# A change to a kernel

A Trainium2 kernel in raw Bass. Each change is traced through the code before it is run; then its result is given, and at the end why.

## The inputs

From the reference program:

~~~python
kernel_name = 'mk_xattn_seq_d4_seqx_r4_5b8101'
~~~

The reference program's inputs, by name, type and shape:

~~~text
x: float32 [32, 128, 256]
ctx_1024: float32 [32, 128, 256]
mask_SxS2_ik0: int32 [128, 128]
mask_Bx1x1xS2_if1: int32 [32, 1, 1, 128]
L0_xattn_Wq1: float32 [16, 256, 16]
L0_xattn_Wk1: float32 [16, 256, 16]
L0_xattn_Wv1: float32 [16, 256, 16]
L0_xattn_Wq2: float32 [16, 256, 16]
L0_xattn_Wk2: float32 [16, 256, 16]
L0_xattn_Wv2: float32 [16, 256, 16]
L0_xattn_ln1_g: float32 [256]
L0_xattn_ln1_b: float32 [256]
L0_xattn_ln2_g: float32 [256]
L0_xattn_ln2_b: float32 [256]
L0_xattn_ln3_g: float32 [256]
L0_xattn_ln3_b: float32 [256]
L0_xattn_fc1_w: float32 [256, 256]
L0_xattn_fc1_b: float32 [256]
L0_xattn_fc2_w: float32 [256, 256]
L0_xattn_fc2_b: float32 [256]
L1_xattn_self_wq: float32 [256, 256]
L1_xattn_self_bq: float32 [256]
L1_xattn_self_wk: float32 [256, 256]
L1_xattn_self_bk: float32 [256]
L1_xattn_self_wv: float32 [256, 256]
L1_xattn_self_bv: float32 [256]
L1_xattn_self_wo: float32 [256, 256]
L1_xattn_self_bo: float32 [256]
L1_xattn_cross_wq: float32 [256, 256]
L1_xattn_cross_bq: float32 [256]
L1_xattn_cross_wk: float32 [256, 256]
L1_xattn_cross_bk: float32 [256]
L1_xattn_cross_wv: float32 [256, 256]
L1_xattn_cross_bv: float32 [256]
L1_xattn_cross_wo: float32 [256, 256]
L1_xattn_cross_bo: float32 [256]
L1_xattn_ff_w1: float32 [256, 1024]
L1_xattn_ff_b1: float32 [1024]
L1_xattn_ff_w2: float32 [1024, 256]
L1_xattn_ff_b2: float32 [256]
L1_xattn_n1_g: float32 [256]
L1_xattn_n1_b: float32 [256]
L1_xattn_n2_g: float32 [256]
L1_xattn_n2_b: float32 [256]
L1_xattn_n3_g: float32 [256]
L1_xattn_n3_b: float32 [256]
L2_xattn_Wq: float32 [256, 1024]
L2_xattn_bq: float32 [1024]
L2_xattn_Wk: float32 [256, 1024]
L2_xattn_bk: float32 [1024]
L2_xattn_Wv: float32 [256, 1024]
L2_xattn_bv: float32 [1024]
L2_xattn_Wo: float32 [1024, 256]
L2_xattn_bo: float32 [256]
L2_xattn_gamma: float32 [256]
L2_xattn_beta: float32 [256]
L3_xattn_W_qkv: float32 [768, 256]
L3_xattn_b_qkv: float32 [768]
L3_xattn_W_o: float32 [256, 256]
L3_xattn_b_o: float32 [256]
L3_xattn_ln_gamma: float32 [256]
L3_xattn_ln_beta: float32 [256]
~~~

## The kernel

This version passes the check below. Parts that the changes do not touch are left out, as marked.

~~~python
from contextlib import ExitStack
import numpy as np
import concourse.bass as bass
from concourse import mybir
ALU = mybir.AluOpType
# ... lines 6 to 11 stand in the diff
BATCH, SEQ, D, HEADS = 32, 128, 256, 16
KC = D // P
DK, DK2 = 16, 64
FF0, FF1 = 256, 1024
STREAMS = 4
ROUNDS = BATCH // STREAMS
ATTS = 6
HU = HEADS // 2
UNITS = ATTS * STREAMS * 2
BIG = 2.0 ** 100
EPS = 1e-5
WIDE = 4
MASKED_BY_LENGTH = (0, 1)
WEIGHTS = [("q0", D), ("k0", D), ("v0", D), ("q1", D), ("k1", D), ("v1", D), ("f0", FF0), ("g0", D),
           ("q2", D), ("k2", D), ("v2", D), ("o2", D), ("q3", D), ("k3", D), ("v3", D), ("o3", D),
           ("f1", FF1), ("g1", D), ("q4", HEADS * DK2), ("k4", HEADS * DK2), ("v4", HEADS * DK2), ("o4", D),
# ... lines 28 to 37 stand in the diff
    at, out = 0, {}
    for name, n in parts:
        out[name] = at
        at += width(n)
    return out, at
W_AT, W_COLS = {}, 0
for _name, _n in WEIGHTS:
    W_AT[_name] = W_COLS
# ... lines 46 to 52 stand in the diff
XT_AFTER = [None, ("att", 0), ("att", 1), ("ff", 1), ("att", 2), ("att", 3), ("ff", 3), ("att", 4)]
XT_FOR_ATT = [0, 1, 3, 4, 6, 7]
def make_order():
    extra = {}
    def put(step, slot, *item):
        extra.setdefault((step, slot), []).append(item)
# ... lines 59 to 90 left out
ORDER = make_order()
# ... lines 92 to 97 left out
    for it in ORDER:
# ... lines 99 to 104 left out
    after = {("ff", 1): "o2", ("att", 2): "o3", ("ff", 3): "o4", ("att", 4): "o5", ("att", 1): "g0", ("att", 3): "g1"}
    return [(after[n[:2]], n[2]) for n in norms() if n[:2] in after], after
INDEX = {
    "tile": [it for it in ORDER if it[0] in BY_ACT | BY_DVE],
    "tile_act": [it for it in ORDER if it[0] in BY_ACT],
    "tile_dve": [it for it in ORDER if it[0] in BY_DVE],
    "unit": [it[1] for it in ORDER if it[0] == "S"],
    "half": [it[1:] for it in ORDER if it[0] == "PV"],
    "ctx": [it[1] for it in ORDER if it[0] == "PV" and it[2] == 1 and (it[1] % 2 == 1 or unit(it[1])[0] == WIDE)],
    "e1": [it[1:] for it in ORDER if it[0] == "E1"],
    "residual": [it[1:3] for it in ORDER if it[0] == "E1" and it[1] in (0, 1)],
# ... lines 116 to 121 stand in the diff
}
COUNT = {k: len(v) for k, v in INDEX.items()}
AT = {k: {key: i for i, key in enumerate(v)} for k, v in INDEX.items()}
XB_AFTER = xb_pieces()[1]
def build(nc, x, ctx_in, mask_ss, mask_bs, weights, col_bias, row_vec, consts, out):
    with ExitStack() as stack:
        def sb(name, shape, dt=F32):
            return stack.enter_context(nc.sbuf_tensor(name, shape, dt))
        def sem(name):
            return stack.enter_context(nc.semaphore(name))
        W = sb("W", [P, W_COLS])
        RV = sb("RV", [P, ROW_COLS])
        CB = sb("CB", [P, CB_COLS])
        ident = sb("ident", [P, P])
        ident_b = sb("ident_b", [P, P], BF16)
        causal_b = sb("causal_b", [P, P], BF16)
# ... lines 138 to 145 stand in the diff
        per_pair = lambda name, shape, dt=F32: [sb(f"{name}{i}", shape, dt) for i in range(2)]
        x_in, c_in = per_stream("x_in", [P, D]), per_stream("c_in", [P, D])
# ... lines 148 to 155 stand in the diff
        LB = [v[0:HU, 2 * D:2 * D + HU * P // 2].bitcast(BF16) for v in V64]
        q0 = per_pair("q0_", [P, 2, HU])
        rsum = per_pair("rsum", [P, HEADS])
        Pr = per_pair("Pr", [P, HU * P])
        PT = per_pair("PT", [P, 4 * P])
        nmax = per_pair("nmax", [P, HU])
        wsum, wrec = per_pair("wsum", [P, HU]), per_pair("wrec", [P, HU])
        stats, mv, rstd, xc = sb("stats", [P, 6]), sb("mv", [P, 2]), per_pair("rstd", [P, 1]), sb("xc", [P, D])
        ne, cnt, crec, lval, lrow = (sb("ne", [HU, P]), sb("cnt", [HU, 1]), sb("crec", [HU, 1]), sb("lval", [HU, 1]),
                                     sb("lrow", [HU, P], BF16))
        absmax = sb("absmax", [P, 1])
        ps = lambda name, n: stack.enter_context(nc.psum_tensor(name, [P, n], F32))
        SC = [ps("SC0", 1024), ps("SC1", 1024)]
        OTp = ps("OTp", 512)
        M = [ps(f"M{i}", 512) for i in range(3)]
        w_in = {name: sem(f"w_{name}") for name, _ in WEIGHTS}
        rows_in, rows_late_in, cols_in, consts_in, masks_in = (sem("rows_in"), sem("rows_late_in"), sem("cols_in"),
                                                               sem("consts_in"), sem("masks_in"))
        m_loaded, mask_done = [sem(f"m_loaded{s}") for s in range(STREAMS)], sem("mask_done")
        x_loaded, c_loaded, stored = ([sem(f"x_loaded{s}") for s in range(STREAMS)],
                                      [sem(f"c_loaded{s}") for s in range(STREAMS)],
                                      [sem(f"stored{s}") for s in range(STREAMS)])
        ready_dve, ready_act = sem("ready_dve"), sem("ready_act")
        cols_scaled = sem("cols_scaled")
        scores = sem("scores")
        context = sem("context")
        tile_full = sem("tile_full")
        tile_act = sem("tile_act")
        tile_dve = sem("tile_dve")
# ... lines 185 to 190 stand in the diff
        recip_done, recip_masked = sem("recip_done"), sem("recip_masked")
        summed, stats_done, var_done, eps_done, centred, normed = (sem("summed"), sem("stats_done"), sem("var_done"),
                                                         sem("eps_done"), sem("centred"), sem("normed"))
        rstd_done, xb_half, xb_done = sem("rstd_done"), sem("xb_half"), sem("xb_done")
        abs0, seen0_done, abs1, seen1_done, cm_done = (sem("abs0"), sem("seen0_done"), sem("abs1"), sem("seen1_done"),
                                                       sem("cm_done"))
        wide_sum, wide_rec, wide_norm = sem("wide_sum"), sem("wide_rec"), sem("wide_norm")
        def weight(name, k, a, b):
            n = dict(WEIGHTS)[name]
# ... lines 200 to 206 stand in the diff
            def wait_nth(s, kind, i):
                assert s in from_one
                eng.wait_ge(s, r * COUNT[kind] + (max(i + 1, 0) + 1))
# ... lines 210 to 215 stand in the diff
        @block.sync
        def _(sp):
# ... lines 218 to 232 stand in the diff
            for s in range(1, STREAMS):
                load(0, s)
            early = ROW_AT[ROWS[ROWS_EARLY][0]]
            sp.dma_start(RV[:, 0:early], row_vec[0:1, 0:early].to_broadcast([P, early])).then_inc(rows_in, 16)
            sp.dma_start(CB[:, :], col_bias[:, :]).then_inc(cols_in, 16)
            sp.dma_start(PT[0][:, 0:P].bitcast(I32), mask_ss[:, :]).then_inc(masks_in, 16)
            for name, _n in WEIGHTS[3:8]:
                load_weight(name)
            sp.dma_start(RV[:, early:ROW_COLS],
                         row_vec[0:1, early:ROW_COLS].to_broadcast([P, ROW_COLS - early])).then_inc(rows_late_in, 16)
            for name, _n in WEIGHTS[8:]:
# ... lines 244 to 256 stand in the diff
                    store(r - 1, s)
            for s in range(STREAMS):
                store(ROUNDS - 1, s)
            for s in range(STREAMS):
                sp.wait_ge(stored[s], 16 * ROUNDS + 16)
        @block.tensor
        def _(pe):
            pe.wait_ge(ready_act, 1)
            pe.wait_ge(ready_dve, 1)
            with pe.Fori(0, ROUNDS) as r:
                wait, wait_nth = waiter(pe, r)
                def free_tile(it):
                    i = AT["tile"][it]
                    if i >= len(M):
                        old = INDEX["tile"][i - len(M)]
                        if old[0] in BY_ACT:
                            wait(tile_act, "tile_act", old)
                        else:
                            wait(tile_dve, "tile_dve", old)
                    else:
                        wait_nth(tile_act, "tile_act", -1)
                        wait_nth(tile_dve, "tile_dve", -1)
                def product(dst, lhsTs, rhss):
                    for k, (a, b) in enumerate(zip(lhsTs, rhss)):
                        last = pe.matmul(dst, a, b, start=(k == 0), stop=(k == len(lhsTs) - 1))
                    return last
                def turn(dst, src, n):
                    for i in range(n):
                        last = pe.transpose(dst[:, i * P:(i + 1) * P], src[:, i * P:(i + 1) * P], ident[:, :])
                    return last
                def by_weight(it, name, src, tiles, first=0):
                    pe.wait_ge(w_in[name], 16)
                    for j in range(tiles):
                        m = (first + j) * P
                        last = product(tile_of(it)[:, j * P:(j + 1) * P],
# ... lines 292 to 298 left out
                for it in ORDER:
# ... lines 300 to 302 left out
                    if kind == "XT":
                        j, s = it[1:]
                        if j == 0:
                            pe.wait_ge(x_loaded[s], r * 16 + 16)
                            src = x_in[s]
                        else:
                            wait(normed, "norm", (*XT_AFTER[j], s))
                            src = X[s]
# ... lines 311 to 319 left out
                    elif kind in ("K", "V"):
                        _, a, s, c = it
                        if a in (0, 2):
                            wait(tile_act, "tile_act", ("XT", XT_FOR_ATT[a], s))
                            src = XT[s]
                        elif a == 1:
                            wait(tile_act, "tile_act", ("CM", s))
                            src = CmT[s % 2]
                        else:
                            wait(tile_act, "tile_act", ("CT", s))
                            src = CT[s]
# ... lines 331 to 334 left out
                    elif kind == "Q":
                        _, a, s, c = it
                        wait(tile_act, "tile_act", ("XT", XT_FOR_ATT[a], s))
                        by_weight(it, f"q{a}", XT[s], 4 if a == WIDE else 2, 4 * c)
                    elif kind == "L":
                        _, a, s, c = it
                        wait(q0_done, "q0", (a, s))
                        wait(tile_dve, "tile_dve", ("K", a, s, 0))
                        pe.matmul(tile_of(it)[0:HU, 0:P], q0[s % 2][:, c, :], KTp[s % 2][:, c * P:(c + 1) * P],
                                  start=True, stop=True).then_inc(tile_full, 1)
                    elif kind == "S":
                        n = it[1]
                        a, s, c = unit(n)
                        wait_nth(probs, "unit", n - 2)
                        q, k, sc = QT[s % 2], KT[s % 2], SC[c]
                        if a == WIDE:
                            wait(tile_act, "tile_act", ("Q", a, s, c))
                            wait(tile_dve, "tile_dve", ("K", a, s, c))
                            for j in range(HU):
                                rows, cols = 64 * (j % 2), (4 * c + j // 2) * P
                                at = (4 * (j % 2) + j // 2) * P
                                last = pe.matmul(sc[:, at:at + P], q[rows:rows + 64, cols:cols + P],
                                                 k[rows:rows + 64, cols:cols + P], start=True, stop=True,
# ... lines 358 to 380 stand in the diff
                        _, n, u = it
                        if unit(n)[0] == WIDE:
                            wait(wide_norm, "wide", n)
                        else:
                            wait(probs, "unit", n)
                        turn(tile_of(it), Pr[n % 2][:, u * 512:(u + 1) * 512], 4).then_inc(tile_full, 1)
                    elif kind == "PV":
                        _, n, u = it
                        a, s, c = unit(n)
                        wait(tile_act, "tile_act", ("T", n, u))
                        if c == 0 and u == 0 or a == WIDE:
                            if n == 0:
                                wait_nth(context_out, "ctx", -1)
                            else:
                                before = [m for m in INDEX["ctx"] if m < n][-1]
                                wait(context_out, "ctx", before)
                        if n % 2 == 0 and u == 0 or a == WIDE:
                            wait(tile_dve, "tile_dve", ("V", a, s, c if a == WIDE else 0))
                        for e in range(4):
                            rhs = PT[u][:, e * P:(e + 1) * P]
                            if a == WIDE:
                                h = HU * c + 2 * e + u
                                last = pe.matmul(OTp[64 * u:64 * u + 64, e * P:(e + 1) * P],
                                                 V64[s % 2][:, h * DK2:(h + 1) * DK2],
                                                 rhs, start=True, stop=True, skip_group_check=True)
                            else:
                                h = HU * c + 4 * u + e
                                cols = (2 * c + u) * P
                                last = pe.matmul(OTp[32 * e:32 * e + 32, cols:cols + P], V16[s % 2][:, h, :], rhs,
                                                 start=True, stop=True, skip_group_check=True)
                        last.then_inc(context, 1)
                    elif kind == "E1":
                        _, a, s, _c = it
                        wait(context_out, "ctx", 8 * a + 2 * s + 1)
                        turn(tile_of(it), OT[s % 2], 4).then_inc(tile_full, 1)
                    elif kind == "E2":
                        _, a, s, _c = it
                        wait(tile_dve, "tile_dve", ("E1", a, s, 0))
                        turn(tile_of(it), O[s % 2], KC).then_inc(tile_full, 1)
                    elif kind == "E3":
                        _, a, s, _c = it
                        if a == WIDE:
                            wait(context_out, "ctx", 8 * a + 2 * s + 1)
                            by_tokens(it, f"o{a}", OT[s % 2], D, chunks=HEADS * DK2 // P)
                        else:
                            wait(tile_act, "tile_act", ("E2", a, s, 0))
                            by_tokens(it, f"o{a}", OnT[s % 2], D)
                    elif kind == "F1":
                        _, a, s, c = it
                        wait(tile_act, "tile_act", ("XT", 2 if a == 1 else 5, s))
                        if a == 1:
                            by_weight(it, "f0", XT[s], FF0 // P)
                        else:
                            by_weight(it, "f1", XT[s], 4, 4 * c)
                    elif kind == "F2":
                        _, a, s, _c = it
                        wait(tile_act, "tile_act", ("F1", a, s, 0 if a == 1 else 1))
# ... lines 438 to 444 stand in the diff
            act.sem_inc(tile_act, 1)
            act.sem_inc(probs, 1)
            act.sem_inc(context_out, 1)
            act.wait_ge(ready_dve, 1)
            act.wait_ge(cols_in, 16)
            act.wait_ge(cols_scaled, 1)
            with act.Fori(0, ROUNDS) as r:
                wait, wait_nth = waiter(act, r)
                for it in ORDER:
# ... lines 454 to 456 left out
                    if kind == "XT":
                        s = it[2]
                        act.activation(XT[s][:, :], tile_of(it)[:, 0:D], ACT.Copy).then_inc(tile_act, 1)
                    elif kind == "CT":
                        act.activation(CT[it[1]][:, :], tile_of(it)[:, 0:D], ACT.Copy).then_inc(tile_act, 1)
                    elif kind == "CM":
                        act.activation(CmT[it[1] % 2], tile_of(it)[:, 0:D], ACT.Copy).then_inc(tile_act, 1)
                    elif kind == "E2":
                        act.activation(OnT[it[2] % 2][:, :], tile_of(it)[:, 0:D], ACT.Copy).then_inc(tile_act, 1)
# ... lines 466 to 480 stand in the diff
                            b = CB_AT["f0" if a == 1 else "f1"] + 4 * c + j
                            last = act.activation(QT[s % 2][:, (4 * c + j) * P:(4 * c + j + 1) * P],
                                                  tile_of(it)[:, j * P:(j + 1) * P], ACT.Relu if a == 1 else ACT.Gelu,
                                                  bias=CB[:, b:b + 1])
                        last.then_inc(tile_act, 1)
                    elif kind == "A":
                        n = it[1]
                        wait(maxima, "unit", n)
                        for h in range(HU):
                            last = act.activation(Pr[n % 2][:, h * P:(h + 1) * P], SC[n % 2][:, h * P:(h + 1) * P],
                                                  ACT.Exp, bias=nmax[n % 2][:, h:h + 1])
                        last.then_inc(probs, 1)
                    elif kind == "T":
                        act.activation(PT[it[2]][:, :], tile_of(it)[:, :], ACT.Copy).then_inc(tile_act, 1)
                    elif kind == "PV" and it[2] == 1 and it[1] in AT["ctx"]:
# ... lines 496 to 512 stand in the diff
            dve.tensor_scalar(mask_ss_b[:, :], PT[0][:, 0:P].bitcast(I32), 0.0, -BIG, ALU.is_equal, ALU.mult)
            for i in range(2):
                dve.memset(V16[i][:, :, DK:DK + 1], 1.0)
                last = dve.memset(V16[i][:, :, DK + 1:32], 0.0)
            last.then_inc(ready_dve, 1)
            dve.sem_inc(tile_dve, 1)
            dve.wait_ge(rows_in, 16)
            dve.wait_ge(cols_in, 16)
            for name, n in COLUMN_BIASES:
                if name[0] == "q":
                    b = CB[:, CB_AT[name]:CB_AT[name] + n // P]
                    last = dve.tensor_scalar(b, b, float(width(int(name[1]))) ** -0.5, None, ALU.mult)
            last.then_inc(cols_scaled, 1)
            with dve.Fori(0, ROUNDS) as r:
                wait, wait_nth = waiter(dve, r)
                def norm(what, a, s):
# ... lines 529 to 531 left out
                    value = dve.to_reg(r * COUNT["norm"] + (AT["norm"][key] + 1))
# ... lines 533 to 538 left out
                    dve.scalar_tensor_tensor(out=xc[:, :], in0=y[:, :], scalar=mv[:, 0:1], in1=row(name + "g"),
                                             op0=ALU.subtract, op1=ALU.mult).then_inc(centred, 1)
# ... lines 541 to 544 left out
                    dve.scalar_tensor_tensor(out=X[s][:, :], in0=xc[:, :], scalar=rstd[i][:, 0:1],
                                             in1=row(name + "b"), op0=ALU.mult, op1=ALU.add).then_inc(normed, 1)
                for it in ORDER:
# ... lines 548 to 550 left out
                    if kind == "XT" and it[1] == 0:
                        s = it[2]
                        dve.wait_ge(x_loaded[s], r * 16 + 16)
                        dve.tensor_reduce(absmax[:, :], x_in[s][:, :], AX_X, ALU.max,
                                          apply_absolute_value=True).then_inc(abs0, 1)
# ... lines 556 to 596 stand in the diff
                            if a in (0, 1):
                                last = dve.tensor_copy(dst, src)
                            else:
                                if a == 2 and s == 0:
                                    dve.wait_ge(rows_late_in, 16)
                                last = dve.tensor_tensor(dst, src, row(f"v{a}").rearrange("p (h d) -> p h d", d=DK),
                                                         ALU.add)
                        last.then_inc(tile_dve, 1)
                    elif kind == "L":
                        _, a, s, c = it
                        key = (a, s, c)
                        dve.tensor_scalar(ne[:, :], tile_of(it)[0:HU, 0:P], 0.0, None, ALU.not_equal).then_inc(tile_dve, 1)
                        wait(tile_dve, "tile_dve", it)
                        dve.tensor_reduce(cnt[:, :], ne[:, :], AX_X, ALU.add).then_inc(len_cnt, 1)
                        wait(len_cnt, "length", key)
                        dve.reciprocal(crec[:, :], cnt[:, :]).then_inc(len_rec, 1)
                        wait(len_rec, "length", key)
                        dve.tensor_scalar(lval[:, :], crec[:, :], cnt[:, 0:1], -BIG, ALU.mult, ALU.mult).then_inc(len_val, 1)
                        wait(len_val, "length", key)
                        dve.tensor_scalar(lrow[:, :], iota[:, :], cnt[:, 0:1], lval[:, 0:1], ALU.is_ge,
# ... lines 617 to 623 stand in the diff
                        wait(scores, "unit", n)
                        i = n % 2
                        dve.tensor_reduce(nmax[i][:, :], SC[i][:, :].rearrange("p (h t) -> p h t", t=P), AX_X, ALU.max,
                                          negate=True).then_inc(maxima, 1)
                    elif kind == "A" and unit(it[1])[0] == WIDE:
                        n = it[1]
                        i = n % 2
                        wait(probs, "unit", n)
                        dve.tensor_reduce(wsum[i][:, :], Pr[i][:, :].rearrange("p (h t) -> p h t", t=P), AX_X,
                                          ALU.add).then_inc(wide_sum, 1)
                        wait(wide_sum, "wide", n)
                        dve.reciprocal(wrec[i][:, :], wsum[i][:, :]).then_inc(wide_rec, 1)
                    elif kind == "E1":
                        _, a, s, _c = it
# ... lines 638 to 654 left out
                            wait(tile_dve, "tile_dve", it)
# ... lines 656 to 669 left out
                    elif kind == "E3":
                        _, a, s, _c = it
                        wait(xb_done, "xb", (f"o{a}", s))
                        dve.tensor_tensor(O[s % 2][:, :], tile_of(it)[:, 0:D], XB[s][:, :], ALU.add).then_inc(tile_dve, 1)
                        wait(tile_dve, "tile_dve", it)
                        norm("att", a, s)
                    elif kind == "F2":
                        _, a, s, _c = it
                        wait(xb_done, "xb", ("g0" if a == 1 else "g1", s))
                        if a == 1:
                            dve.scalar_tensor_tensor(out=O[s % 2][:, :], in0=tile_of(it)[:, 0:D], scalar=seen0[s][:, 0:1],
                                                     in1=XB[s][:, :], op0=ALU.mult, op1=ALU.add).then_inc(tile_dve, 1)
                        else:
                            dve.tensor_tensor(O[s % 2][:, :], tile_of(it)[:, 0:D], XB[s][:, :],
                                              ALU.add).then_inc(tile_dve, 1)
                        wait(tile_dve, "tile_dve", it)
                        norm("ff", a, s)
        @block.gpsimd
# ... lines 688 to 693 stand in the diff
                    key = (what, a, s)
                    i = AT["norm"][key] % 2
                    wait(eps_done, "norm", key)
                    pool.tensor_tensor(rstd[i][:, :], rstd[i][:, :], half[:, :], ALU.pow).then_inc(rstd_done, 1)
                    if (what, a) not in XB_AFTER:
# ... lines 699 to 701 left out
                    if name == "g0":
                        pool.tensor_tensor(XB[s][:, :], row("g0"), seen0[s][:, 0:1].to_broadcast([P, D]),
                                           ALU.mult).then_inc(xb_half, 1)
                        wait(xb_half, "stream", s)
                        pool.tensor_tensor(XB[s][:, :], XB[s][:, :], X[s][:, :], ALU.add).then_inc(xb_done, 1)
                    else:
                        if name == "o2" and s == 0:
                            pool.wait_ge(rows_late_in, 16)
                        pool.tensor_tensor(XB[s][:, :], X[s][:, :], row(name), ALU.add).then_inc(xb_done, 1)
                for it in ORDER:
                    kind = it[0]
                    if kind == "A" and unit(it[1])[0] == WIDE:
                        n = it[1]
                        i = n % 2
                        wait(wide_rec, "wide", n)
# ... lines 717 to 722 stand in the diff
                        after_norm("att", it[1], it[2])
                    elif kind == "F2":
                        after_norm("ff", it[1], it[2])
def shape_constants():
    c = np.zeros((P, C_COLS), np.float32)
    p = np.arange(P)[:, None]
    t = np.arange(P)[None, :]
    c[:, C_AT["ident"]:][:, :P] = p == t
    c[:, C_AT["causal"]:][:, :P] = np.where(t > p, -BIG, 0.0)
# ... lines 732 to 738 stand in the diff
    from concourse.bass_utils import run_bass_kernel_spmd as run
    v = {k: np.asarray(a) for k, a in inputs.items()}
    heads_last = lambda w: np.ascontiguousarray(np.transpose(w, (1, 0, 2)).reshape(D, -1))
    L0, L1, L2, L3 = "L0_xattn_", "L1_xattn_", "L2_xattn_", "L3_xattn_"
    qkv = v[L3 + "W_qkv"]
    w = {
# ... lines 745 to 747 left out
        "q2": v[L1 + "self_wq"], "k2": v[L1 + "self_wk"], "v2": v[L1 + "self_wv"], "o2": v[L1 + "self_wo"],
        "q3": v[L1 + "cross_wq"], "k3": v[L1 + "cross_wk"], "v3": v[L1 + "cross_wv"], "o3": v[L1 + "cross_wo"],
        "f1": v[L1 + "ff_w1"], "g1": v[L1 + "ff_w2"],
        "q4": v[L2 + "Wq"], "k4": v[L2 + "Wk"], "v4": v[L2 + "Wv"], "o4": v[L2 + "Wo"],
        "q5": qkv[:D].T, "k5": qkv[D:2 * D].T, "v5": qkv[2 * D:].T, "o5": v[L3 + "W_o"].T,
# ... lines 753 to 765 stand in the diff
    arrays["col_bias"] = np.ascontiguousarray(
        np.concatenate([cb[name].reshape(-1, P).T for name, _ in COLUMN_BIASES], axis=1))
    arrays["row_vec"] = np.ascontiguousarray(np.concatenate([rows[name] for name, _ in ROWS])[None, :])
    arrays["consts"] = shape_constants()
    arrays["x"] = np.ascontiguousarray(v["x"])
    arrays["ctx_in"] = np.ascontiguousarray(v["ctx_1024"])
# ... lines 772 to 780 left out
~~~

## The check

Each version is built for the chip and then run in the instruction-level simulator with its race detector on. The run must end, and the outputs must be finite and agree with the reference within bounds. A version can fail by a data race, a semaphore race, a deadlock, NaN or inf, wrong values, a read of memory that it has not written, or a refusal by the build. The simulator fills memory that was never written with NaN and refuses most reads of bytes that still belong to an earlier tile. The race detector takes semaphore waits and drains, with what follows from them, as order. Queue order serves between TensorE's matmuls and transposes, except in the row-tile case below; on another engine it does not order a compute instruction's write after an earlier compute instruction's read, whatever the distance. It also counts as data races, when nothing orders them, two engines on one PSUM bank and 32-partition quadrant, reads included; two matmuls from different row tiles of one tiling mode into one bank and quadrant; and two Pool instructions in which different Q7 cores both read or both write the same 16 partitions, the cores being counted from each operand's start partition. A wait on an engine's compute instruction covers its earlier compute instructions. Most reads of SBUF or PSUM bytes last written under another tensor's name are refused, padding included.

## Change 1, to the kernel above

~~~diff
--- before.py
+++ after.py
@@ -6,6 +6,7 @@
 ACT = mybir.ActivationFunctionType
 AX_X = mybir.AxisListType.X
 F32 = mybir.dt.float32
+F32R = mybir.dt.float32r
 BF16 = mybir.dt.bfloat16
 I32 = mybir.dt.int32
 P = 128
@@ -28,10 +29,10 @@
            ("q5", D), ("k5", D), ("v5", D), ("o5", D)]
 W_ROWS = {"g1": FF1, "o4": HEADS * DK2}
 COLUMN_BIASES = [("f0", FF0), ("q2", D), ("k2", D), ("q3", D), ("k3", D), ("f1", FF1),
-                 ("q4", HEADS * DK2), ("k4", HEADS * DK2), ("q5", D), ("k5", D)]
+                 ("q4", HEADS * DK2), ("k4", HEADS * DK2), ("v4", HEADS * DK2), ("q5", D), ("k5", D)]
 ROWS = [("ln0g", D), ("ln0b", D), ("ln1g", D), ("ln1b", D), ("lnfg", D), ("lnfb", D), ("g0", D),
         ("v2", D), ("o2", D), ("ln2g", D), ("ln2b", D), ("v3", D), ("o3", D), ("ln3g", D), ("ln3b", D),
-        ("g1", D), ("lnhg", D), ("lnhb", D), ("v4", HEADS * DK2), ("o4", D), ("ln4g", D), ("ln4b", D),
+        ("g1", D), ("lnhg", D), ("lnhb", D), ("o4", D), ("ln4g", D), ("ln4b", D),
         ("v5", D), ("o5", D), ("ln5g", D), ("ln5b", D)]
 ROWS_EARLY = 7
 def offsets(parts, width=lambda n: n):
@@ -46,7 +47,7 @@
     W_COLS += W_ROWS.get(_name, D) // P * _n
 CB_AT, CB_COLS = offsets(COLUMN_BIASES, lambda n: n // P)
 ROW_AT, ROW_COLS = offsets(ROWS)
-CONSTS = [("ident", P), ("causal", P), ("khead", 4), ("qhead", HU), ("iota", P), ("hsel", HU * P)]
+CONSTS = [("ident", P), ("causal", P), ("khead", 4), ("qhead", HU), ("iota", P)]
 C_AT, C_COLS = offsets(CONSTS)
 LN_OF = {("att", 0): "ln0", ("att", 1): "ln1", ("ff", 1): "lnf", ("att", 2): "ln2", ("att", 3): "ln3",
          ("ff", 3): "lnh", ("att", 4): "ln4", ("att", 5): "ln5"}
@@ -116,6 +117,8 @@
     "norm": norms(),
     "xb": xb_pieces()[0],
     "length": [it[1:] for it in ORDER if it[0] == "L"],
+    "k_narrow": [it[1:3] for it in ORDER if it[0] == "K" and it[1] != WIDE],
+    "q_narrow": [it[1:3] for it in ORDER if it[0] == "Q" and it[1] != WIDE],
     "q0": [it[1:3] for it in ORDER if it[0] == "Q" and it[1] in MASKED_BY_LENGTH],
     "stream": list(range(STREAMS)),
     "wide": [n for n in range(UNITS) if unit(n)[0] == WIDE],
@@ -138,8 +141,7 @@
         khead = sb("khead", [P, 4])
         qhead = sb("qhead", [P, HU])
         iota = sb("iota", [HU, P])
-        hsel_b = sb("hsel_b", [HU, HU * P], BF16)
-        ones_b = sb("ones_b", [HU, P], BF16)
+        ones_b = sb("ones_b", [64, P], BF16)
         half = sb("half", [P, 1])
         mask_ss_b = sb("mask_ss_b", [P, P], BF16)
         per_stream = lambda name, shape, dt=F32: [sb(f"{name}{s}", shape, dt) for s in range(STREAMS)]
@@ -148,8 +150,21 @@
         X, XB = per_stream("X", [P, D]), per_stream("XB", [P, D])
         XT, CT = per_stream("XT", [P, D]), per_stream("CT", [P, D])
         seen0, seen1 = per_stream("seen0_", [P, 1]), per_stream("seen1_", [P, 1])
-        mask_bs_i, mask_bs_b = per_stream("mask_bs_i", [1, P], I32), per_stream("mask_bs_b", [1, P], BF16)
-        QT, KT = per_pair("QT", [P, 8 * P]), per_pair("KT", [P, 8 * P])
+        mask_rows_i, mask_rows_b = per_pair("mask_bs_i", [64, P], I32), per_pair("mask_bs_b", [64, P], BF16)
+        mask_row = [slice(32 * (s % 2), 32 * (s % 2) + 1) for s in range(STREAMS)]
+        mask_bs_i = [mask_rows_i[s // 2][mask_row[s], :] for s in range(STREAMS)]
+        mask_bs_b = [mask_rows_b[s // 2][mask_row[s], :] for s in range(STREAMS)]
+        def wide_and_parts(name, cols, parts):
+            offset = nc.sbuf_base
+            return sb(name, [P, cols]), [nc.alloc_sbuf_tensor_at(part, [P, n], F32R, offset=offset + 4 * at)[:, :]
+                                         for part, at, n in parts]
+        QT, KT, Qall, Qhigh, Qlow, Kspread = [], [], [], [], [], []
+        for i in range(2):
+            q, parts = wide_and_parts(f"QT{i}", 8 * P, [(f"Qhigh{i}_0", 0, D), (f"Qhigh{i}_1", D, D), (f"Qlow{i}", 2 * D, D)])
+            QT, Qall, Qhigh, Qlow = QT + [q], Qall + [q[:, 3 * D:4 * D]], Qhigh + [parts[0:2]], Qlow + [parts[2]]
+            k, parts = wide_and_parts(f"KT{i}", 2 * 8 * P, [(f"Kspread{i}_{u}", u * 8 * P, 8 * P) for u in range(2)])
+            KT, Kspread = KT + [k], Kspread + [parts]
+        Kall, Kparts = sb("Kall", [P, D]), [sb(f"Kparts{u}", [P, D]) for u in range(2)]
         V16, V64 = per_pair("V16_", [P, HEADS, 32]), per_pair("V64_", [P, HEADS * DK2])
         OT, O, OnT = per_pair("OT", [P, 8 * P]), per_pair("O", [P, D]), per_pair("OnT", [P, D])
         KTp, CmT = [v[:, 0:D] for v in V64], [v[:, D:2 * D] for v in V64]
@@ -185,6 +200,9 @@
         probs = sem("probs")
         context_out = sem("context_out")
         maxima = sem("maxima")
+        q_high, q_low, q_twice = sem("q_high"), sem("q_low"), sem("q_twice")
+        k_all, k_high, k_low, k_spread0, k_spread1 = (sem("k_all"), sem("k_high"), sem("k_low"),
+                                                      sem("k_spread0"), sem("k_spread1"))
         q0_done = sem("q0_done")
         len_cnt, len_rec, len_val, len_row, len_mask = (sem("len_cnt"), sem("len_rec"),
                                                                 sem("len_val"), sem("len_row"), sem("len_mask"))
@@ -200,7 +218,7 @@
             return W[:, W_AT[name] + k * n + a:W_AT[name] + k * n + b]
         def row(name, n=D, at=0):
             return RV[:, ROW_AT[name] + at:ROW_AT[name] + at + n]
-        from_one = (tile_act, probs, context_out, tile_dve)
+        from_one = (tile_act, probs, context_out, tile_dve, k_spread1)
         def waiter(eng, r):
             def wait(s, kind, key):
                 eng.wait_ge(s, r * COUNT[kind] + (AT[kind][key] + 1 + (s in from_one)))
@@ -210,6 +228,11 @@
             return wait, wait_nth
         def tile_of(it):
             return M[AT["tile"][it] % len(M)]
+        def spread(eng, s, u):
+            return eng.tensor_tensor(Kspread[s % 2][u].rearrange("p (c e t) -> p c e t", e=4, t=P),
+                                     Kparts[u][:, :].rearrange("p (c t) -> p c t", t=P).unsqueeze(2)
+                                     .to_broadcast([P, 2, 4, P]),
+                                     khead[:, :].unsqueeze(1).unsqueeze(3).to_broadcast([P, 2, 4, P]), ALU.mult)
         def width(a):
             return DK2 if a == WIDE else DK
         block = stack.enter_context(nc.Block())
@@ -218,15 +241,14 @@
             def load(r, s):
                 sp.dma_start(x_in[s][:, :], x[r * STREAMS + s, :, :]).then_inc(x_loaded[s], 16)
                 sp.dma_start(c_in[s][:, :], ctx_in[r * STREAMS + s, :, :]).then_inc(c_loaded[s], 16)
-                sp.dma_start(mask_bs_i[s][:, :], mask_bs[bass.ds(r * STREAMS + s, 1), :]).then_inc(m_loaded[s], 16)
+                sp.dma_start(mask_bs_i[s], mask_bs[bass.ds(r * STREAMS + s, 1), :]).then_inc(m_loaded[s], 16)
             def load_weight(name):
                 rows, n = W_ROWS.get(name, D), dict(WEIGHTS)[name]
                 dst = W[:, W_AT[name]:W_AT[name] + rows // P * n].rearrange("p (k n) -> p k n", n=n)
                 sp.dma_start(dst, weights[name].rearrange("(k p) n -> p k n", p=P)).then_inc(w_in[name], 16)
             for s in range(STREAMS):
                 sp.sem_inc(stored[s], 16)
-            sp.dma_start(Pr[0][:, :], consts[:, 0:HU * P]).then_inc(consts_in, 16)
-            sp.dma_start(Pr[1][:, 0:C_COLS - HU * P], consts[:, HU * P:C_COLS]).then_inc(consts_in, 16)
+            sp.dma_start(Pr[0][:, 0:C_COLS], consts[:, :]).then_inc(consts_in, 16)
             load(0, 0)
             for name in ("k0", "q0", "v0"):
                 load_weight(name)
@@ -244,13 +266,13 @@
                 load_weight(name)
             def store(r, s):
                 value = sp.to_reg(r * COUNT["norm"] + (AT["norm"][("att", 5, s)] + 1))
-                sp.wait_ge(consts_in, 32)
+                sp.wait_ge(consts_in, 16)
                 sp.wait_ge(normed, value)
                 sp.dma_start(out[r * STREAMS + s, :, :], X[s][:, :]).then_inc(stored[s], 16)
             with sp.Fori(1, ROUNDS) as r:
                 for s in range(STREAMS):
                     value = sp.to_reg((r - 1) * STREAMS + (s + 1))
-                    sp.wait_ge(consts_in, 32)
+                    sp.wait_ge(consts_in, 16)
                     sp.wait_ge(cm_done, value)
                     load(r, s)
                 for s in range(STREAMS):
@@ -358,23 +380,27 @@
                                                  skip_group_check=True)
                             last.then_inc(scores, 1)
                             continue
-                        wait(tile_act, "tile_act", ("Q", a, s, 0))
-                        wait(tile_dve, "tile_dve", ("K", a, s, 0))
+                        wait(q_low, "q_narrow", (a, s))
+                        wait(q_twice, "q_narrow", (a, s))
+                        wait(k_spread0, "k_narrow", (a, s))
+                        wait(k_spread1, "k_narrow", (a, s))
                         if a in MASKED_BY_LENGTH:
                             wait(len_mask, "length", (a, s, c))
                         for u in range(2):
-                            terms = [(q[64 * u:64 * u + 64, c * P:(c + 1) * P],
-                                      k[64 * u:64 * u + 64, c * 512:(c + 1) * 512])]
+                            rows = slice(64 * u, 64 * u + 64)
+                            parts = Kspread[s % 2][u]
+                            terms = [(Qhigh[s % 2][u][:, c * P:(c + 1) * P], parts[:, c * 512:(c + 1) * 512]),
+                                     (Qlow[s % 2][rows, c * P:(c + 1) * P], parts[rows, c * 512:(c + 1) * 512])]
                             heads = lambda mask: mask.unsqueeze(1).to_broadcast([mask.shape[0], 4, P])
                             if a == 0:
                                 terms.append((ident_b[:, :], heads(causal_b[:, :])))
                             if a in MASKED_BY_LENGTH:
-                                terms.append((ones_b[:, :], LB[c][:, u * 512:(u + 1) * 512]))
+                                terms.append((ones_b[0:HU, :], LB[c][:, u * 512:(u + 1) * 512]))
                             if a == 2:
                                 terms.append((ident_b[:, :], heads(mask_ss_b[:, :])))
                             if a == 3:
                                 wait(mask_done, "stream", s)
-                                terms.append((ones_b[0:1, :], heads(mask_bs_b[s][:, :])))
+                                terms.append((ones_b[mask_row[s], :], heads(mask_bs_b[s])))
                             last = product(sc[:, u * 512:(u + 1) * 512], *zip(*terms))
                         last.then_inc(scores, 1)
                     elif kind == "T":
@@ -438,7 +464,7 @@
                         by_tokens(it, "g0" if a == 1 else "g1", QT[s % 2], D, chunks=(FF0 if a == 1 else FF1) // P)
         @block.scalar
         def _(act):
-            act.wait_ge(consts_in, 32)
+            act.wait_ge(consts_in, 16)
             act.activation(ident[:, :], Pr[0][:, C_AT["ident"]:C_AT["ident"] + P], ACT.Copy)
             act.activation(ident_b[:, :], Pr[0][:, C_AT["ident"]:C_AT["ident"] + P], ACT.Copy)
             act.activation(causal_b[:, :], Pr[0][:, C_AT["causal"]:C_AT["causal"] + P], ACT.Copy).then_inc(ready_act, 1)
@@ -466,15 +492,32 @@
                     elif kind == "Q":
                         _, a, s, c = it
                         scale = float(width(a)) ** -0.5
-                        if a in (0, 1):
-                            last = act.activation(QT[s % 2][:, 0:D], tile_of(it)[:, 0:D], ACT.Copy, scale=scale)
-                        else:
-                            for j in range(4 if a == WIDE else 2):
+                        if a == WIDE:
+                            for j in range(4):
                                 b = CB_AT[f"q{a}"] + 4 * c + j
                                 last = act.activation(QT[s % 2][:, (4 * c + j) * P:(4 * c + j + 1) * P],
-                                                      tile_of(it)[:, j * P:(j + 1) * P], ACT.Identity, bias=CB[:, b:b + 1],
-                                                      scale=scale)
+                                                      tile_of(it)[:, j * P:(j + 1) * P], ACT.Identity,
+                                                      bias=CB[:, b:b + 1], scale=scale)
+                            last.then_inc(tile_act, 1)
+                            continue
+                        q = Qall[s % 2]
+                        if a in (0, 1):
+                            last = act.activation(q, tile_of(it)[:, 0:D], ACT.Copy, scale=scale)
+                        else:
+                            for j in range(2):
+                                b = CB_AT[f"q{a}"] + j
+                                last = act.activation(q[:, j * P:(j + 1) * P], tile_of(it)[:, j * P:(j + 1) * P],
+                                                      ACT.Identity, bias=CB[:, b:b + 1], scale=scale)
                         last.then_inc(tile_act, 1)
+                        wait(tile_act, "tile_act", it)
+                        for u in range(2):
+                            rows = slice(64 * u, 64 * u + 64)
+                            last = act.activation(Qhigh[s % 2][u][rows, :], q[rows, :], ACT.Copy)
+                        last.then_inc(q_high, 1)
+                        for u in range(2):
+                            rows, twice = slice(64 * u, 64 * u + 64), slice(64 - 64 * u, P - 64 * u)
+                            last = act.activation(Qhigh[s % 2][u][twice, :], q[rows, :], ACT.Copy)
+                        last.then_inc(q_twice, 1)
                     elif kind == "F1":
                         _, a, s, c = it
                         for j in range(2 if a == 1 else 4):
@@ -496,17 +539,20 @@
                         n = it[1]
                         a, s, c = unit(n)
                         wait(context, "half", (n, 1))
-                        at = 512 * c if a == WIDE else 0
-                        act.activation(OT[s % 2][:, at:at + 512], OTp[:, :], ACT.Copy).then_inc(context_out, 1)
+                        if a == WIDE:
+                            for e in range(4):
+                                b = CB_AT[f"v{a}"] + 4 * c + e
+                                last = act.activation(OT[s % 2][:, (4 * c + e) * P:(4 * c + e + 1) * P],
+                                                      OTp[:, e * P:(e + 1) * P], ACT.Identity, bias=CB[:, b:b + 1])
+                        else:
+                            last = act.activation(OT[s % 2][:, 0:512], OTp[:, :], ACT.Copy)
+                        last.then_inc(context_out, 1)
         @block.vector
         def _(dve):
-            dve.wait_ge(consts_in, 32)
-            late = HU * P
+            dve.wait_ge(consts_in, 16)
             for dst, name, rows, n in ((khead, "khead", P, 4), (qhead, "qhead", P, HU), (iota, "iota", HU, P)):
                 dve.tensor_copy(dst[:, :], Pr[0][0:rows, C_AT[name]:C_AT[name] + n])
-            at = C_AT["hsel"]
-            dve.tensor_copy(hsel_b[:, 0:late - at], Pr[0][0:HU, at:late])
-            dve.tensor_copy(hsel_b[:, late - at:HU * P], Pr[1][0:HU, 0:C_COLS - late])
+            dve.wait_ge(ready_act, 1)
             dve.memset(ones_b[:, :], 1.0)
             dve.memset(half[:, :], -0.5)
             dve.wait_ge(masks_in, 16)
@@ -556,41 +602,58 @@
                         wait(abs0, "stream", s)
                         dve.tensor_scalar(seen0[s][:, :], absmax[:, :], 0.0, None, ALU.is_gt).then_inc(seen0_done, 1)
                         dve.wait_ge(m_loaded[s], r * 16 + 16)
-                        dve.tensor_scalar(mask_bs_b[s][:, :], mask_bs_i[s][:, :], 0.0, -BIG, ALU.is_equal,
+                        dve.tensor_scalar(mask_bs_b[s], mask_bs_i[s], 0.0, -BIG, ALU.is_equal,
                                           ALU.mult).then_inc(mask_done, 1)
                     elif kind == "K":
                         _, a, s, c = it
-                        k, t = KT[s % 2], tile_of(it)
+                        t = tile_of(it)
                         if a == WIDE:
                             b = CB_AT[f"k{a}"] + 4 * c
-                            last = dve.tensor_tensor(k[:, c * 512:(c + 1) * 512].rearrange("p (j t) -> p j t", t=P),
+                            last = dve.tensor_tensor(KT[s % 2][:, c * 512:(c + 1) * 512].rearrange("p (j t) -> p j t", t=P),
                                                      t[:, :].rearrange("p (j t) -> p j t", t=P),
                                                      CB[:, b:b + 4].unsqueeze(2).to_broadcast([P, 4, P]), ALU.add)
-                        else:
-                            for j in range(2):
-                                dst = k[:, j * 512:(j + 1) * 512].rearrange("p (e t) -> p e t", t=P)
-                                src = t[:, j * P:(j + 1) * P].unsqueeze(1).to_broadcast([P, 4, P])
-                                own = khead[:, :].unsqueeze(2).to_broadcast([P, 4, P])
-                                if a in (0, 1):
-                                    last = dve.tensor_tensor(dst, src, own, ALU.mult)
-                                else:
-                                    b = CB_AT[f"k{a}"] + j
-                                    last = dve.scalar_tensor_tensor(out=dst, in0=src, scalar=CB[:, b:b + 1], in1=own,
-                                                                    op0=ALU.add, op1=ALU.mult)
-                            if a in MASKED_BY_LENGTH:
-                                last = dve.tensor_copy(KTp[s % 2], t[:, 0:D])
-                        last.then_inc(tile_dve, 1)
-                    elif kind == "Q" and it[1] in MASKED_BY_LENGTH:
+                            last.then_inc(tile_dve, 1)
+                            continue
+                        if a in (0, 1):
+                            k = KTp[s % 2]
+                            dve.tensor_copy(k, t[:, 0:D]).then_inc(tile_dve, 1)
+                        else:
+                            k, b = Kall[:, :], CB_AT[f"k{a}"]
+                            dve.tensor_tensor(k.rearrange("p (j t) -> p j t", t=P),
+                                              t[:, 0:D].rearrange("p (j t) -> p j t", t=P),
+                                              CB[:, b:b + 2].unsqueeze(2).to_broadcast([P, 2, P]),
+                                              ALU.add).then_inc(tile_dve, 1)
+                        wait(tile_dve, "tile_dve", it)
+                        wait_nth(k_spread1, "k_narrow", AT["k_narrow"][(a, s)] - 1)
+                        own, other = (slice(0, 64), slice(64, P)), (slice(64, P), slice(0, 64))
+                        for u in range(2):
+                            last = dve.tensor_copy(Kparts[u][own[u], :].bitcast(F32R), k[own[u], :])
+                        last.then_inc(k_high, 1)
+                        wait(k_high, "k_narrow", (a, s))
+                        for u in range(2):
+                            last = dve.tensor_tensor(Kparts[u][other[u], :].bitcast(F32R), k[own[u], :],
+                                                     Kparts[u][own[u], :], ALU.subtract)
+                        last.then_inc(k_low, 1)
+                        wait(k_low, "k_narrow", (a, s))
+                        spread(dve, s, 0).then_inc(k_spread0, 1)
+                    elif kind == "Q" and it[1] != WIDE:
                         _, a, s, c = it
                         wait(tile_act, "tile_act", it)
-                        first = QT[s % 2][:, 0:D].rearrange("p (c t) -> p c t", t=P)[:, :, 0:1]
-                        dve.tensor_tensor(q0[s % 2][:, :, :], first.to_broadcast([P, 2, HU]),
-                                          qhead[:, :].unsqueeze(1).to_broadcast([P, 2, HU]), ALU.mult).then_inc(q0_done, 1)
+                        first = Qall[s % 2].rearrange("p (c t) -> p c t", t=P)[:, :, 0:1]
+                        if a in MASKED_BY_LENGTH:
+                            dve.tensor_tensor(q0[s % 2][:, :, :], first.to_broadcast([P, 2, HU]),
+                                              qhead[:, :].unsqueeze(1).to_broadcast([P, 2, HU]),
+                                              ALU.mult).then_inc(q0_done, 1)
+                        wait(q_high, "q_narrow", (a, s))
+                        for u in range(2):
+                            rows = slice(64 * u, 64 * u + 64)
+                            last = dve.tensor_tensor(Qlow[s % 2][rows, :], Qall[s % 2][rows, :],
+                                                     Qhigh[s % 2][u][rows, :].bitcast(F32), ALU.subtract)
+                        last.then_inc(q_low, 1)
                     elif kind == "V":
                         _, a, s, c = it
                         if a == WIDE:
-                            last = dve.tensor_tensor(V64[s % 2][:, 512 * c:512 * (c + 1)], tile_of(it)[:, :],
-                                                     row("v4", 512, 512 * c), ALU.add)
+                            last = dve.tensor_copy(V64[s % 2][:, 512 * c:512 * (c + 1)], tile_of(it)[:, :])
                         else:
                             src = tile_of(it)[:, 0:D].rearrange("p (h d) -> p h d", d=DK)
                             dst = V16[s % 2][:, :, 0:DK]
@@ -617,7 +680,7 @@
                                           ALU.mult).then_inc(len_row, 1)
                         wait(len_row, "length", key)
                         dve.tensor_tensor(LB[c].rearrange("p (h t) -> p h t", t=P),
-                                          hsel_b[:, :].rearrange("p (h t) -> p h t", t=P),
+                                          ident[0:HU, 0:HU].unsqueeze(2).to_broadcast([HU, HU, P]),
                                           lrow[:, :].unsqueeze(1).to_broadcast([HU, HU, P]), ALU.mult).then_inc(len_mask, 1)
                     elif kind == "S":
                         n = it[1]
@@ -688,6 +751,7 @@
         def _(pool):
             pool.wait_ge(ready_dve, 1)
             pool.wait_ge(rows_in, 16)
+            pool.sem_inc(k_spread1, 1)
             with pool.Fori(0, ROUNDS) as r:
                 wait, wait_nth = waiter(pool, r)
                 def after_norm(what, a, s):
@@ -717,6 +781,10 @@
                         p = Pr[i][:, :].rearrange("p (h t) -> p h t", t=P)
                         pool.tensor_tensor(p, p, wrec[i][:, :].unsqueeze(2).to_broadcast([P, HU, P]),
                                            ALU.mult).then_inc(wide_norm, 1)
+                    elif kind == "K" and it[1] != WIDE:
+                        _, a, s, c = it
+                        wait(k_low, "k_narrow", (a, s))
+                        spread(pool, s, 1).then_inc(k_spread1, 1)
                     elif kind == "E1" and it[1] in (0, 1):
                         after_norm("att", it[1], it[2])
                     elif kind == "E3":
@@ -732,7 +800,6 @@
     c[:, C_AT["khead"]:][:, :4] = p % 64 // DK == np.arange(4)[None, :]
     c[:, C_AT["qhead"]:][:, :HU] = p // DK == np.arange(HU)[None, :]
     c[:, C_AT["iota"]:][:, :P] = t
-    c[:, C_AT["hsel"]:][:, :HU * P] = np.repeat(p % HU == np.arange(HU)[None, :], P, axis=1)
     return c
 def kernel(**inputs):
     import concourse.bacc as bacc
@@ -753,13 +820,13 @@
     }
     b3 = v[L3 + "b_qkv"]
     cb = {"f0": v[L0 + "fc1_b"], "q2": v[L1 + "self_bq"], "k2": v[L1 + "self_bk"], "q3": v[L1 + "cross_bq"],
-          "k3": v[L1 + "cross_bk"], "f1": v[L1 + "ff_b1"], "q4": v[L2 + "bq"], "k4": v[L2 + "bk"],
+          "k3": v[L1 + "cross_bk"], "f1": v[L1 + "ff_b1"], "q4": v[L2 + "bq"], "k4": v[L2 + "bk"], "v4": v[L2 + "bv"],
           "q5": b3[:D], "k5": b3[D:2 * D]}
     rows = {"ln0g": v[L0 + "ln1_g"], "ln0b": v[L0 + "ln1_b"], "ln1g": v[L0 + "ln2_g"], "ln1b": v[L0 + "ln2_b"],
             "lnfg": v[L0 + "ln3_g"], "lnfb": v[L0 + "ln3_b"], "g0": v[L0 + "fc2_b"], "v2": v[L1 + "self_bv"],
             "o2": v[L1 + "self_bo"], "ln2g": v[L1 + "n1_g"], "ln2b": v[L1 + "n1_b"], "v3": v[L1 + "cross_bv"],
             "o3": v[L1 + "cross_bo"], "ln3g": v[L1 + "n2_g"], "ln3b": v[L1 + "n2_b"], "g1": v[L1 + "ff_b2"],
-            "lnhg": v[L1 + "n3_g"], "lnhb": v[L1 + "n3_b"], "v4": v[L2 + "bv"], "o4": v[L2 + "bo"],
+            "lnhg": v[L1 + "n3_g"], "lnhb": v[L1 + "n3_b"], "o4": v[L2 + "bo"],
             "ln4g": v[L2 + "gamma"], "ln4b": v[L2 + "beta"], "v5": b3[2 * D:], "o5": v[L3 + "b_o"],
             "ln5g": v[L3 + "ln_gamma"], "ln5b": v[L3 + "ln_beta"]}
     arrays = {f"w_{name}": np.ascontiguousarray(w[name]) for name, _ in WEIGHTS}
~~~

### Trace

1. Hunks in order.
 - F32R is added. `v4` moves from ROWS to COLUMN_BIASES. `hsel` leaves CONSTS. INDEX gains `k_narrow` and `q_narrow`.
 - `ones_b` becomes [64,P]. The four mask tensors become two [64,P] pairs, used at rows 0 and 32.
 - `QT` carries aliases Qhigh0, Qhigh1 and Qlow at columns 0, 256 and 512, with Qall at 768:1024 under the `QT` name. `KT` doubles and carries two Kspread aliases. `Kall` and `Kparts` are new.
 - Eight semaphores are added, and `k_spread1` joins `from_one`. `consts` becomes one DMA with a count of 16.
 - The PE narrow scores become f32r products with new waits. ACT splits Q and adds the v4 bias to the context. DVE splits K and Q. LB uses `ident`. Pool does one spread. The host arrays follow.

2. Constants. C_COLS = 128+128+4+8+128 = 396, which fits the 1024 columns of `Pr[0]`. There is one DMA, so 16 is its full count, and all four waits now say 16. DVE adds `dve.wait_ge(ready_act, 1)`. ACT increments it after its third activation and only then reaches `act.wait_ge(ready_dve, 1)`, so there is no cycle. That wait also orders the later read of `ident[0:HU, 0:HU]`, which equals the removed selector (p == h for p < 8).

3. Space in bytes, padded to 32.
 - W is 22528 columns = 90112; RV is 25·1024 = 25600; CB is 46·4, so 192. Running sum 115904.
 - The small constants come to 2144, the six per-stream sets 24576, seen 256, masks 1536: 144416.
 - QT 8192, KT 16384, Kall and Kparts 3072: 172064.
 - V16 4096, V64 8192, OT 8192, O and OnT 4096: 196640.
 - q0 and rsum 256, Pr 8192, PT 4096, nmax/wsum/wrec 192, stats/mv/rstd/xc 1152, the length set and absmax 896: 211424.
 - About 208 KiB is 212992, so roughly 1.5 KiB remains. The aliases name an explicit offset inside QT and KT.

4. Can a read meet bytes last written under another name? S reads `Qhigh[u]` on all 128 rows. ACT writes rows 64u.. before `q_high` and the other half before `q_twice`. Qlow's two halves come before `q_low`. Each Kspread's 1024 columns are written whole by `spread`. A WIDE unit reads QT 0:1024, rewritten by Q c=0 and c=1, and KT 0:1024, rewritten by K c=0 and c=1. F1 writes exactly the columns F2 reads. Qall is both written and read as QT. Names match throughout.

5. Arithmetic. `Kparts[u]` holds the high part in its own rows and the low part in the others; `khead` repeats every 64 rows. The first term gives Qhigh·Khigh + Qhigh·Klow, the second Qlow·Khigh on rows 64u. Only low·low is dropped, so accuracy stays near fp32.

6. `k_spread1` counts: Pool adds 1 before the loop. For index m in round r, DVE waits `wait_nth(..., m - 1)` = r·COUNT + m + 1, with COUNT = 20. At r=0, m=0 the value is 1, met by the seed; m=1 needs 2, the first spread; r=1, m=0 needs 21, all of round 0; r=7, m=19 needs 160. PE waits r·20 + m + 2. `Kparts[1]` is therefore rewritten only after Pool has read it.

7. `Kparts[0]` is read by DVE's own `spread(dve, s, 0)`, and the next K does not wait on `k_spread0`. Is its rewrite an unordered write after read? Before that write stands `wait(tile_dve, "tile_dve", it)`, where `it` is the new K's first instruction, issued after the old spread. A wait on an engine's compute instruction covers its earlier compute instructions, so the old read is complete. `Kall` and KTp are re-entered only after `wait(k_low, ...)` of the previous K, which covers both reads.

8. Kspread1 is written by Pool after `wait(k_low, ...)`. DVE reaches `k_low` after the same K tile wait from which the passing code overwrote KT, so the older S reads are already behind it. For WIDE, KT uses 0:1024 only, within the Kspread0 range that the passing code also covered.

9. Qall, Qhigh and Qlow reuse. PE's S waits on `q_low` and `q_twice`, so all DVE and ACT readers for that stream precede its scores. ACT's next write into this buffer already came after those scores. DVE writes Qlow only after `tile_act` of the new Q.
 The wider range has one new neighbour: Q of attention 5, stream 0 now writes columns 768:1024, which WIDE unit 37 (stream 2, c=1) reads. The passing narrow Q wrote 0:256 only. The placement of Q in `make_order` is left out. Its source XT needs the attention-4 norm of stream 0, after units 32 and 33, and K(5,0) had to follow unit 37 because it overwrote all of KT[0]. Nothing printed puts Q ahead of that unit, but no printed line closes this fully.

10. Row tiles. Bank u receives 128-row, 64-row at 64u, and 32-row products. The mask term now sits at row 0 or 32 by stream parity. Units (3,0,0) and (3,1,0) therefore put different 32-row tiles into the same SC0 bank. Before the second, PE runs `wait_nth(probs, "unit", n - 2)`; probs follows maxima, which follows scores of n−2, so the first product has completed. The 64-row pieces pair row tile u with bank u, and WIDE's `at` does the same with j%2.

11. Operands. `ones_b[mask_row[s], :]` and `mask_bs_b[s]` share a start partition of 0 or 32. Both inputs of each DVE subtract start in the same quadrant, avoiding the Vector hang the Trainium skill describes for two SBUF inputs in different quadrants. Every f32r matmul operand is written as F32R. `spread` has three free dims. The skill names three 3-D patterns for the Vector tensor-tensor layout, and three free dims fit that if the partition is counted apart. Pool touches SBUF only, always from partition 0.

12. The v4 bias. WIDE probabilities are normalised before T through `wait(wide_norm, ...)`, so each row sums to one and the bias may follow the product. OTp row 64u+d, block e holds head 8c+2e+u, thus channel 128(4c+e)+p, matching CB column 4c+e. Only names beginning with q are scaled. The increment follows the fourth activation.

13. Deadlock. New waits between engines look back in ORDER only: DVE K on Pool's previous K, DVE Q on ACT's same item, Pool K on DVE's same item, PE S on all of them. PE, ACT, DVE and Pool all walk ORDER, so these waits form no cycle.

14. Weighing. No certain fault appears. The riskiest new access is the rewrite of `Kparts[0]`, closed by `wait(tile_dve, "tile_dve", it)`. What remains open is the placement of Q of attention 5 in the unseen order, and the builder's handling of the alias offsets. The forecast is a pass.

Verdict before the run: it passes the check (chance of passing: 77 in 100).

### Result

The version passed the check.

## Why change 1 passed

A near version failed with a data race:

~~~text
RaceCondition: Serialization hazard (Pool instruction with Q7 core 4 writing SBUF partitions 64-79 then Pool instruction with Q7 core 0 writing SBUF partitions 64-79): the earlier instruction is Pool instruction #6 and engine Pool is only synchronized with Pool instructions through #4 when the current instruction issues; two Q7 cores both reading, or both writing, the same 16 SBUF partitions at the same time can corrupt data and hang the Pool engine (seen on trn2 hardware). Make the Pool engine wait for the earlier instruction's completion before it issues the current one.
Earlier instruction:
[cut]
~~~

From that version to this one (the hunks that bear on the fault; 7 others are left out):

~~~diff
--- before.py
+++ after.py
@@ -513,4 +515,8 @@
                             last = act.activation(Qhigh[s % 2][u][rows, :], q[rows, :], ACT.Copy)
                         last.then_inc(q_high, 1)
+                        for u in range(2):
+                            rows, twice = slice(64 * u, 64 * u + 64), slice(64 - 64 * u, P - 64 * u)
+                            last = act.activation(Qhigh[s % 2][u][twice, :], q[rows, :], ACT.Copy)
+                        last.then_inc(q_twice, 1)
                     elif kind == "F1":
                         _, a, s, c = it
@@ -780,13 +786,4 @@
                         wait(k_low, "k_narrow", (a, s))
                         spread(pool, s, 1).then_inc(k_spread1, 1)
-                    elif kind == "Q" and it[1] != WIDE:
-                        _, a, s, c = it
-                        value = pool.to_reg(r * COUNT["tile_act"] + (AT["tile_act"][it] + 2))
-                        pool.wait_ge(rows_in, 16)
-                        pool.wait_ge(tile_act, value)
-                        for u in range(2):
-                            rows, twice = slice(64 * u, 64 * u + 64), slice(64 - 64 * u, P - 64 * u)
-                            last = pool.tensor_copy(Qhigh[s % 2][u][twice, :], Qall[s % 2][rows, :])
-                        last.then_inc(q_twice, 1)
                     elif kind == "E1" and it[1] in (0, 1):
                         after_norm("att", it[1], it[2])
~~~

The weak spot is the duplication of each high Q half into the other 64 partitions, which f32r scores need before `parts[:, c * 512:(c + 1) * 512]` is multiplied. Here ACT does it: `last = act.activation(Qhigh[s % 2][u][twice, :], q[rows, :], ACT.Copy)`, which keeps this write off the Q7 cores.

The near version issued `pool.tensor_copy(Qhigh[s % 2][u][twice, :], Qall[s % 2][rows, :])`. For u=0 `twice` is 64 to 127, and cores are counted from an operand's start partition, so core 0 writes partitions 64-79. A 128-partition Pool instruction starting at 0, likely `spread(pool, s, 1)`, writes 64-79 with core 4. The message says exactly that: core 4, then core 0, with Pool synchronized only through #4 when the earlier one is #6. That the two write different tensors does not help: the rule, stated by the message and the check, is per 16 partitions. The Trainium skill adds that consecutive Pool instructions are no barrier between Q7 cores.

With those copies gone, every printed Pool compute operand covers partitions from 0, so each core always meets its own 16. PE still gets the data through `wait(q_twice, "q_narrow", (a, s))`.

On a chip. No chip run of this version is shown, and a pass in the simulator leaves that open.

The trace in hindsight. The forecast was right. Step 11 decided it with "Pool touches SBUF only, always from partition 0", but the Q7 core rule behind that fact was not named, and step 14 called the rewrite of `Kparts[0]` the riskiest access instead. Step 1 is false in "The four mask tensors": `per_stream` made four of each of two names, so eight became four. Step 4 is false in "A WIDE unit reads QT 0:1024", and likewise for KT: with `(4 * c + j // 2) * P` a unit reads only columns 512c to 512c+511, so it takes the units c=0 and c=1 together to read 0:1024; its conclusion stands, since Q and K of the same c rewrite each half. Step 9's "one new neighbour" leaves out its twin in the other buffer: Q of attention 5, stream 1, against unit 39. The byte total 211424 and the counts 21 and 160 recount correctly. The pass settles, for the check, step 9's doubt about Q of attention 5 and step 14's about alias offsets. Step 9 rested on the left-out `make_order`; step 8's ordering against older scores leaned on the passing code.

To carry over. When partition-shifting copies are given to Pool or taken from it, count the Q7 cores from each operand's start partition and compare with every earlier Pool instruction whose completion Pool has not waited for, even where the tensors differ.
